# A change to a kernel

A Trainium2 kernel in raw Bass for eight cores. Each change is traced through the code before it is run; then its result is given, and at the end why.

## The inputs

From the reference program:

~~~python
kernel_name = 'mk_macaron_d2_jaxref_r8_62f761'
~~~

The reference program's inputs, by name, type and shape, before any split over the cores:

~~~text
L0_attn_x: float32 [4, 512, 128]
L0_attn_qkv_w: float32 [3072, 128]
L0_attn_out_w: float32 [128, 1024]
L0_attn_bias_p: float32 [16, 1, 1]
L0_attn_bias_a: float32 [16, 1, 1]
L0_attn_rope_freqs: float32 [32]
L0_ffn_gate_w: float32 [32, 128]
L0_ffn_gate_b: float32 [32]
L0_ffn_w1: float32 [32, 129, 512]
L0_ffn_w2: float32 [32, 513, 128]
L1_attn_Wq: float32 [128, 128]
L1_attn_Wk: float32 [128, 128]
L1_attn_Wv: float32 [128, 128]
L1_attn_Wo: float32 [128, 128]
L1_ffn_w_gate: float32 [352, 128]
L1_ffn_w_up: float32 [352, 128]
L1_ffn_w_down: float32 [128, 352]
~~~

## The kernel

This version passes the check below. Parts that the changes do not touch are left out, as marked.

~~~python
import math
from contextlib import ExitStack
import numpy as np
import concourse.bass as bass
from concourse import mybir
F32 = mybir.dt.float32
I32 = mybir.dt.int32
F32R = mybir.dt.float32r
ALU = mybir.AluOpType
ACT = mybir.ActivationFunctionType
AX = mybir.AxisListType
NCORES = 8
P = 128
B, S, D = 4, 512, 128
TB = S // P
TO = TB // 2
SO = TO * P
OWN = ((0, 3), (1, 2))
KEYS = (2 * P, 4 * P)
E, H1 = 32, 512
NJ = 4
NR = E // NJ
NC1 = H1 // P
LN_EPS = 1e-5
I4, BLK = 352, 16
I4P = 384
GR = 88
BIG = 3.0e38
WIN = S + 3 * P
NU = 8
SLOPES = [2.0 ** (-0.5 * (h + 1)) for h in range(16)]
def at(e, sem, value):
    if value <= 0:
        return
    e.wait_ge(sem, value)
class Chain:
    def __init__(self, e, sem):
        self.e, self.sem, self.n = e, sem, 0
    def __call__(self, ins):
        ins.then_inc(self.sem, 1)
        self.n += 1
        self.e.wait_ge(self.sem, self.n)
def build(nc, a, out):
    ctx = ExitStack()
    with ctx:
        def sb(name, shape, dt=F32):
            return ctx.enter_context(nc.sbuf_tensor(name, shape, dt))
        def sem(name):
            return ctx.enter_context(nc.semaphore(name))
# ... lines 50 to 58 left out
        wd = sb("wd", [P, 3, D])
        ident = sb("ident", [P, P])
        wo0 = sb("wo0", [P, 8, D])
        wqkv = sb("wqkv", [P, 8, 3, P])
# ... lines 63 to 71 left out
        CT = gat[:, 2, :].rearrange("p (t m) -> p t m", t=TB)
        scr = sb("scr", [P, 6, 512])
        SS = sb("SS", [P, 2, S])
        qcos = sb("qcos", [P, S])
        RB = sb("RB", [P, TB, P])
# ... lines 77 to 95 left out
        PS = ctx.enter_context(nc.psum_tensor("PS", [P, 8, 512], F32))
        phase1, phase2 = ExitStack(), ExitStack()
        def own(stack, name, shape, dt=F32):
            return stack.enter_context(nc.sbuf_tensor(name, shape, dt))
# ... lines 100 to 115 left out
        QS0, KH0, KL0 = (QS0_even, QS0_odd), (KH0_even, KH0_odd), (KL0_even, KL0_odd)
        EARLY_V = 4
        def V0(n):
            v = W1[:, 16 * WIN + n * S:16 * WIN + (n + 1) * S] if n < EARLY_V else gat[:, 0, :]
            return v.rearrange("p (k m) -> p k m", k=4)
        LOW = (low_bits[:, 0, :], low_bits[:, 1, :])
        COSP = (qcos[:, :], kcs[:, 0, :])
        SINP = (gat[:, 3, :], kcs[:, 1, :])
        HIGH = (scr[:, 5, :], gat[:, 1, :])
        OT = gat[:, 2, :]
        PP = scr[:, 0:4, :]
        RS = scr[:, 4, :]
        phase2.close()
        PT1 = own(phase2, "PT1", [P, 2, 4, 4, SO])
        V1 = own(phase2, "V1", [P, TB, D])
        RB1 = own(phase2, "RB1", [P, TO, P])
        K4 = own(phase2, "K4", [P, 4, S], F32R)
        Q4 = own(phase2, "Q4", [P, 4, SO])
        wo1 = own(phase2, "wo1", [P, 4, D])
        wqk1 = own(phase2, "wqk1", [P, 2, 4, P])
        wv1 = own(phase2, "wv1", [P, D])
        phase2.close()
        phase1.close()
        QP1 = own(phase1, "QP1", [P, 4, 4, SO], F32R)
        SS1 = own(phase1, "SS1", [P, 3, S])
        VS1 = own(phase1, "VS1", [P, 4, 4, 4, 32])
        q_xs, q_m, q_e = (own(phase1, n, [P, 2, 2 * I4]) for n in ("q_xs", "q_m", "q_e"))
        q_sc, q_ri = (own(phase1, n, [P, 2, 2 * I4 // BLK]) for n in ("q_sc", "q_ri"))
        f_sg, f_h = (own(phase1, n, [P, 2, 2, I4]) for n in ("f_sg", "f_h"))
        f_hq = own(phase1, "f_hq", [P, 2, 2, I4P])
        f_hT = own(phase1, "f_hT", [P, 2, 2, 3, P])
        phase1.close()
        s_bar = sem("stage_ended")
        s_dve, s_pool = sem("dve_own"), sem("pool_own")
        s_ldx, s_ldc = sem("x_loaded"), sem("constants_loaded")
        s_ldd, s_ldg = sem("fp4_down_loaded"), [sem(f"fp4_{n}_loaded") for n in ("gate", "up")]
        s_ldb, s_ldq = sem("expert_biases_loaded"), sem("wqkv_loaded")
        s_ldo = sem("wo0_loaded")
        s_w1 = [sem(f"w1_experts{g}_loaded") for g in range(NR)]
        s_w2 = [sem(f"w2_experts{g}_loaded") for g in range(NR)]
        s_ld1 = sem("attn1_weights_loaded")
        s_idt, s_io, s_hmk, s_zer, s_sl1 = (sem("ident_ready"), sem("iotas_ready"), sem("head_mask_ready"), sem("masks_zeroed"),
                                            sem("sel1_ready"))
        s_d1, s_dm = sem("key_minus_query_ready"), sem("causal_tables_ready")
        s_gwz, s_gw = sem("gate_pads_zeroed"), sem("gate_ready")
        s_st, s_ln, s_std, s_xn = sem("stats_ready"), sem("variance_ready"), sem("std_ready"), sem("xn_ready")
        s_tp, s_xT = sem("xT_in_psum"), sem("xT_ready")
        s_lg, s_nm, s_ex, s_C = sem("logits_ready"), sem("logit_max_ready"), sem("logit_exp_ready"), sem("C_ready")
        s_ctp, s_CT, s_mps, s_mT = sem("CT_in_psum"), sem("CT_ready"), sem("merged_in_psum"), sem("merged_ready")
        s_h, s_hg, s_htp, s_hT = sem("hidden_in_psum"), sem("hidden_ready"), sem("hiddenT_in_psum"), sem("hiddenT_ready")
        s_ops, s_o, s_y0 = sem("expert_out_in_psum"), sem("expert_out_ready"), sem("moe_y_in_psum")
        s_log, s_tab = sem("distance_logs_ready"), sem("distance_tables_ready")
        s_wq, s_wtp, s_wcp = sem("fp4_weights_quantised"), sem("fp4_weights_in_psum"), sem("fp4_weights_ready")
        s_trig, s_trg = sem("angles_ready"), sem("trig_ready")
        s_fxt, s_fxT = sem("fp4_xT_in_psum"), sem("fp4_xT_ready")
        s_q1, s_qx, s_qh = sem("h0_scaled"), sem("quantised_x_ready"), [sem(f"quantised_h{p}_ready") for p in range(2)]
        s_ga, s_up, s_sg, s_hm, s_tph, s_hqT, s_dn = (sem("gate_in_psum"), sem("up_in_psum"), sem("silu_ready"), sem("h_ready"), sem("hqT_in_psum"),
                                                sem("hqT_ready"), sem("down_in_psum"))
        s_eps, s_wo1z, s_xTo = sem("eps_ready"), sem("wo1_zeroed"), sem("own_xT_ready")
        s_fin, s_out = sem("out_tiles_ready"), sem("out_stored")
        block = ctx.enter_context(nc.Block())
        def end_stage(e):
            e.drain().then_inc(s_bar, 1)
        def wait_stage(e, k):
            at(e, s_bar, 5 * k)
        def barrier(e, k):
            end_stage(e)
            wait_stage(e, k)
        XN_BEFORE = (0, 4, 8, 12, 16, 20)
        def ln_dve(e, ch, l, src, tiles):
            ln_stats(e, ch, l, src, tiles)
            ln_apply(e, src, range(tiles))
        def ln_stats(e, ch, l, src, tiles):
            for t in range(tiles):
                last = e.bn_stats(st[:, t, :], src[:, t, :])
            last.then_inc(s_st, 1)
            e.wait_ge(s_st, l + 1)
            for t in range(tiles):
                last = e.bn_aggr(mv[:, t, :], st[:, t, :])
            last.then_inc(s_ln, 1)
            e.wait_ge(s_std, l + 1)
            ch(e.reciprocal(rstd[:, 0:tiles], std[:, 0:tiles]))
        def ln_apply(e, src, tiles):
            for t in tiles:
                e.tensor_scalar(xn[:, t, :], src[:, t, :], mv[:, t, 0:1], rstd[:, t:t + 1], ALU.subtract, ALU.mult).then_inc(s_xn, 1)
        def ln_table(e, l):
            e.activation(warm[:, l:l + 1], eps[:, 0:1], ACT.Sqrt)
        def ln_act(e, l, tiles):
            e.wait_ge(s_ln, l + 1)
            e.activation(std[:, 0:tiles], mv[:, 0:tiles, 1], ACT.Sqrt, bias=eps[:, 0:1]).then_inc(s_std, 1)
            e.activation(warm[:, 6 + l:7 + l], eps[:, 0:1], ACT.Silu if l in (3, 5) else ACT.Exp)
            wait_stage(e, l)
        def keep_warm(e, bank, count):
            for _ in range(count):
                e.matmul(PS[:, bank, 0:P], ident[:, :], ident[:, :], start=True, stop=True)
        def xt_pe(e, l, k):
            for t in range(TB):
                e.wait_ge(s_xn, XN_BEFORE[l] + t + 1)
                last = e.transpose(PS[:, 0, t * P:(t + 1) * P], xn[:, t, :], ident[:, :])
            last.then_inc(s_tp, 1)
        def xt_act(e, k):
            e.wait_ge(s_tp, k + 1)
            e.activation(xT[:, :], PS[:, 0, :], ACT.Copy).then_inc(s_xT, 1)
        WARM_LN, WARM_COPY, WARM_TOP8, WARM_QUANT, WARM_H = 8, 4, 14, (22, 14), (18, 10)
        def moe_pe(e, r, k):
            if r == 1:
                keep_warm(e, 2, WARM_LN)
            xt_pe(e, 2 * r, k)
            if r == 0:
                e.wait_ge(s_gw, 1)
            else:
                keep_warm(e, 2, WARM_COPY)
            e.wait_ge(s_xT, k + 1)
            e.matmul(PS[:, 4, :], gwTp[:, :], xT[:, :], start=True, stop=True).then_inc(s_lg, 1)
            if r == 0:
                e.wait_ge(s_ldb, 16)
                e.wait_ge(s_sl1, 1)
            e.matmul(PS[:, 1, :], sel1[:, :], b1p, start=True, stop=False, skip_group_check=True)
            e.matmul(PS[:, 3, 0:D], sel1[:, :], b2p, start=True, stop=False, skip_group_check=True)
            if r == 1:
                keep_warm(e, 2, WARM_TOP8)
            e.wait_ge(s_C, r + 1)
            for t in range(TB):
                last = e.transpose(PS[:, 5, t * P:(t + 1) * P], prob[:, t * P:(t + 1) * P], ident[:, :])
            last.then_inc(s_ctp, 1)
            keep_warm(e, 2, WARM_COPY)
            e.wait_ge(s_CT, r + 1)
            for t in range(TB):
                last = e.matmul(PS[:, 6, 0:P], xn[:, t, :], CT[:, t, :], start=(t == 0), stop=(t == TB - 1))
            last.then_inc(s_mps, 1)
            e.wait_ge(s_mT, r + 1)
            for g in range(NR):
                e.wait_ge(s_w1[g], 16 * (r + 1))
                for j in range(NJ):
                    last = e.matmul(PS[32 * j:32 * j + NR, 1, :], mTm[:, j, NR * g:NR * g + NR], w1_sb[:, NJ * g + j, :],
                                    start=False, stop=(g == NR - 1), skip_group_check=True)
            last.then_inc(s_h, 1)
            e.wait_ge(s_hg, r + 1)
            for c in range(NC1):
                last = e.transpose(PS[:, 2, c * P:(c + 1) * P], hsb[:, c::NC1], ident[:, :])
            last.then_inc(s_htp, 1)
            e.wait_ge(s_hT, r + 1)
            for g in range(NR):
                if r == 0 and g >= NR // 2:
                    keep_warm(e, 7, WARM_COPY)
                e.wait_ge(s_w2[g], 16 * (r + 1))
                for c in range(NC1):
                    for j in range(NJ):
                        last = e.matmul(PS[32 * j:32 * j + NR, 3, 0:D], hTm[:, c, j, NR * g:NR * g + NR],
                                        w2_sb[:, NJ * g + j, c, :], start=False, stop=(g == NR - 1 and c == NC1 - 1),
                                        skip_group_check=True)
            last.then_inc(s_ops, 1)
            e.wait_ge(s_o, r + 1)
            for t in range(TB):
                last = e.matmul(PS[:, 7, t * P:(t + 1) * P], prob[:, t * P:(t + 1) * P], o_sb[:, :], start=True, stop=True,
                                skip_group_check=True)
            last.then_inc(s_y0, 1)
            if r == 1:
                prep_pe(e)
        def moe_act(e, r, k):
            ln_act(e, 2 * r, TB)
            xt_act(e, k)
            e.wait_ge(s_nm, r + 1)
            e.activation(expl, prob, ACT.Exp, bias=col[:, 0:1], accum_out=col[:, 1:2]).then_inc(s_ex, 1)
            e.wait_ge(s_ctp, r + 1)
            e.activation(gat[:, 2, :], PS[:, 5, :], ACT.Copy).then_inc(s_CT, 1)
            if r == 0:
                prep_act(e)
            e.wait_ge(s_h, r + 1)
            e.activation(hsb, PS[:, 1, :], ACT.Gelu).then_inc(s_hg, 1)
            if r == 0:
                e.wait_ge(s_pc, 1)
                e.wait_ge(s_abs, 1)
                for h in range(16):
                    e.activation(T0[:, h, :], dist[:, :], ACT.Ln, bias=1.0, scale=acol[:, h:h + 1]).then_inc(s_log, 1)
            e.wait_ge(s_ops, r + 1)
            e.activation(o_sb[:, :], PS[:, 3, 0:D], ACT.Copy).then_inc(s_o, 1)
            ln_table(e, 2 * r + 1)
            if r == 1:
                prep_copies(e)
        s_pc, s_abs = sem("attn0_bias_scales_ready"), sem("distances_ready")
        def table(e, h):
            e.wait_ge(s_log, h + 1)
            e.tensor_scalar(T0[:, h, :], T0[:, h, :], pcol[:, h:h + 1], None, ALU.mult).then_inc(s_tab, 1)
        def moe_dve(e, ch, r):
            ln_dve(e, ch, 2 * r, x, TB)
            wait_stage(e, 2 * r)
            if r == 0:
                e.wait_ge(s_ldc, 16)
                e.wait_ge(s_gwz, 1)
                e.tensor_copy(gwTp[:, :].rearrange("p (j b) -> p j b", j=NJ)[:, :, 0:NR],
                              gwT.rearrange("p (r j) -> p j r", j=NJ)).then_inc(s_gw, 1)
            else:
                e.memset(wdraw_p[:, I4:], 0.0)
                e.wait_ge(s_ldd, 16)
                weight_scale(e, ch, *down_weight())
# ... lines 312 to 349 left out
        MAGIC = 1.5 * 2.0 ** 22
        def quant_scale(e, ch, src, sc, ri):
            ch(e.tensor_reduce(sc, src, AX.X, ALU.max, apply_absolute_value=True))
            ch(e.tensor_scalar(sc, sc, 1.0 / 6.0, 1e-12, ALU.mult, ALU.max))
            ch(e.reciprocal(ri, sc))
        def quant_magic(e, ch, src, ri, xs, ex, m):
            ch(e.scalar_tensor_tensor(xs, src, 1.0 - 2.0 ** -22, ri, ALU.mult, ALU.mult))
            ch(e.tensor_scalar(ex, xs.bitcast(I32), 0x7F800000, None, ALU.bitwise_and))
            return e.tensor_scalar(m, ex.bitcast(F32), 1.0, MAGIC, ALU.max, ALU.mult)
        def bc(sc, nb):
            return sc.unsqueeze(2).broadcast_to([sc.shape[0], nb, BLK])
        def blocks(v):
            return v.rearrange("p (n k) -> p n k", k=BLK)
        def weight_operands(rows, nb):
            n = nb * BLK
            return q8_sc[0:rows, 0:nb], q8_ri[0:rows, 0:nb], q8_xs[0:rows, 0:n], q8_e[0:rows, 0:n], q8_m[0:rows, 0:n]
        def weight_scale(e, ch, w, rows, nb):
            sc, ri, xs, ex, m = weight_operands(rows, nb)
            quant_scale(e, ch, blocks(w), sc, ri)
            ch(quant_magic(e, ch, blocks(w), bc(ri, nb), blocks(xs), blocks(ex.bitcast(I32)), blocks(m)))
        def weight_round(e, ch, w, rows, nb):
            sc, ri, xs, ex, m = weight_operands(rows, nb)
            ch(e.tensor_tensor(xs, xs, m, ALU.add))
            ch(e.tensor_tensor(xs, xs, m, ALU.subtract))
            e.tensor_tensor(blocks(w), blocks(xs), bc(sc, nb), ALU.mult).then_inc(s_wq, 1)
        def gate_up(half):
            return wraw[0:GR, 4 * half:4 * half + 4, :].rearrange("p j d -> p (j d)"), GR, 4 * D // BLK
        def down_weight():
            return wdraw, P, I4 // BLK
# ... lines 379 to 384 left out
        UT = (TB // 2, TO // 2)
        def q_operands(r, kind, p):
            nt = UT[r]
            if kind == "x":
                src = dst = blocks(xn[:, nt * p:nt * p + nt, :].rearrange("p t d -> p (t d)"))
                n = nt * D
            else:
                src = blocks(f_h[:, p, 0:nt, :].rearrange("p t i -> p (t i)"))
                dst = f_hq[:, p, 0:nt, 0:I4].rearrange("p t (n k) -> p t n k", k=BLK)
                n = nt * I4
            return src, dst, [v[:, p, 0:n] for v in (q_xs, q_e, q_m)], [v[:, p, 0:n // BLK] for v in (q_sc, q_ri)]
# ... lines 396 to 408 left out
        def banks(r, p, first):
            return slice(first, first + 2) if UT[r] == 2 else slice(first + p, first + p + 1)
        def h_tile(r, p, k):
            return TB * r + UT[r] * p + k
        def h_parts(r, p, k):
            return r + 1 if p == 0 else UT[0] * r + k + 1
        def fp4_pe(e, r):
            nt = UT[r]
            def gate_up(p):
# ... lines 418 to 420 left out
                for k in range(nt):
                    last = e.transpose(PS[:, 0, k * P:(k + 1) * P], xn[:, nt * p + k, :], ident[:, :])
                last.then_inc(s_fxt, 1)
                if p == 0:
                    keep_warm(e, 6, WARM_COPY - 1)
                e.wait_ge(s_fxT, n + 1)
                at(e, s_hm, n if nt == 2 else 2 * r)
                for bank, half, sem in ((2, 0, s_ga), (4, I4, s_up)):
                    for k in range(nt):
                        t = nt * p + k
                        last = e.matmul(PS[:, banks(r, p, bank).start + k, 0:I4], xT[:, t * P:(t + 1) * P], wgu[:, half:half + I4],
                                        start=True, stop=True)
                    last.then_inc(sem, 1)
            def down(p):
                for k in range(nt):
                    i = h_tile(r, p, k)
                    e.wait_ge(s_qh[p], h_parts(r, p, k))
                    at(e, s_hqT, i - 1 if nt == 2 else TB)
                    for c in range(3):
                        last = e.transpose(PS[:, banks(r, p, 6).start + k, c * P:(c + 1) * P], f_hq[:, p, k, c * P:(c + 1) * P],
                                           ident[:, :])
                    last.then_inc(s_tph, 1)
                keep_warm(e, 1 - p, 2)
                for k in range(nt):
                    e.wait_ge(s_hqT, h_tile(r, p, k) + 1)
                    for c in range(3):
                        last = e.matmul(PS[:, 1 - p, k * D:(k + 1) * D], f_hT[:, p, k, c, :], wd[:, c, :],
                                        start=(c == 0), stop=(c == 2), skip_group_check=True)
                last.then_inc(s_dn, 1)
            keep_warm(e, 6, WARM_QUANT[r])
            for p in range(2):
                gate_up(p)
            keep_warm(e, 6, WARM_H[r])
            for p in range(2):
                down(p)
        def fp4_act(e, r, l):
            nt = UT[r]
            ln_act(e, l, 2 * nt)
            for p in range(2):
                n = 2 * r + p
                e.wait_ge(s_fxt, n + 1)
                e.activation(xT[:, nt * p * P:nt * (p + 1) * P], PS[:, 0, 0:nt * P], ACT.Copy).then_inc(s_fxT, 1)
                e.wait_ge(s_ga, n + 1)
                e.activation(f_sg[:, p, 0:nt, :], PS[:, banks(r, p, 2), 0:I4], ACT.Silu).then_inc(s_sg, 1)
            for p in range(2):
                for k in range(nt):
                    e.wait_ge(s_tph, h_tile(r, p, k) + 1)
                    e.activation(f_hT[:, p, k, :, :].rearrange("p c m -> p (c m)"), PS[:, banks(r, p, 6).start + k, 0:I4P], ACT.Copy)\
                        .then_inc(s_hqT, 1)
            if r == 0:
                ln_table(e, 4)
        def fp4_dve(e, ch, r, l, src_x):
            nt = UT[r]
            def scale(kind, p):
                src, dst, (xs, ex, mm), (sc, ri) = q_operands(r, kind, p)
                quant_scale(e, ch, src, sc, ri)
                return quant_magic(e, ch, src, bc(ri, sc.shape[-1]), blocks(xs), blocks(ex.bitcast(I32)), blocks(mm))
            ln_stats(e, ch, l, src_x, 2 * nt)
            wait_stage(e, l)
            if r == 0:
                e.memset(f_hq[:, :, :, I4:I4P], 0.0)
            for p in range(2):
                ln_apply(e, src_x, range(nt * p, nt * p + nt))
                e.wait_ge(s_xn, XN_BEFORE[l] + nt * (p + 1))
                ch(scale("x", p))
                quant_round(e, ch, r, "x", p)
            for p in range(2):
                n = 2 * r + p
                e.wait_ge(s_sg, n + 1)
                e.wait_ge(s_up, n + 1)
                e.tensor_tensor(f_h[:, p, 0:nt, :], f_sg[:, p, 0:nt, :], PS[:, banks(r, p, 4), 0:I4], ALU.mult).then_inc(s_hm, 1)
                e.wait_ge(s_hm, n + 1)
                if p == 0:
                    scale("h", p).then_inc(s_q1, 1)
                else:
                    ch(scale("h", p))
                    quant_round(e, ch, r, "h", p)
            for p in range(2):
                e.wait_ge(s_dn, 2 * r + p + 1)
                xv = src_x[:, nt * p:nt * p + nt, :].rearrange("p t d -> p (t d)")
                last = e.scalar_tensor_tensor(xv, PS[:, 1 - p, 0:nt * D], 0.5, xv, ALU.mult, ALU.add)
                if r == 0:
                    ch(last)
                else:
                    last.then_inc(s_fin, 1)
        def fp4_pool(e, ch, r):
            e.wait_ge(s_q1, r + 1)
            quant_round(e, ch, r, "h", 0)
        BOTH = ("scores_in_psum", "scores_ready", "exp_ready", "recip_ready", "recip_spread", "probsT_in_psum",
                "probsT_ready", "rsum_in_psum", "rsum_ready", "v_ready", "out_in_psum", "outT_ready", "y_in_psum")
        ONLY = (("q_in_psum", "k_in_psum", "v_in_psum", "q_rotated", "k_rotated", "q_ready", "k_ready", "q_high", "k_high",
                 "q_low", "k_low", "q_stacked", "k_stacked", "first_q0_masked", "first_q1_masked"),
                ("q_in_psum", "k_in_psum", "v_in_psum", "all_v_ready", "q_high", "k_high", "q_low", "k_low", "q_masked",
                 "probsT_ready_dve"))
        QK = ("q", "k")
        STACKED = (4 * 16, 8 * 16)
        names = {(w, n): sem(f"a{w}_{n}") for w in (0, 1) for n in BOTH + ONLY[w]}
        def g_(w, n):
            return names[(w, n)]
        HB = (2, 4)
        NB = (8, 4)
        QT = (TB, TO)
        def width(w, u):
            return S if w == 0 else KEYS[u % TO]
        def v_bank(n):
            return (2, 3, 6, 7)[n] if n < EARLY_V else 4
        PV_AT, RSUMS_AT, RSUMS_COPY_AT, OUT_AT, Y_AT = (3, 4, 5, 6), 5, 6, 0, 2
        T_LAG, EVAC_LAG = 1, 2
        PT = ((PT0_even, PT0_odd), (PT1[:, 0], PT1[:, 1]))
        LAST = tuple((((0, n // 2, 6), (n // 2, n, 4))) for n in (S, SO))
        RBW = (RB, RB1)
        DVE_EVAC = ((), (1, 5))
        def qk1_bank(n, k):
            if k == 0:
                half = (0, 0, SO, SO)[n]
                return PS[:, (5, 6, 6, 5)[n], half:half + SO]
            return PS[:, (4, 2, 4, 7)[n], :]
        def score_bank(w, U):
            return U % 2 if w == 0 or U < NU else (0, 1, 4)[U % 3]
        def wait_evac(e, w, U):
            if U < 0:
                return
            n, u = divmod(U, NU)
            late = DVE_EVAC[w]
            if u in late:
                e.wait_ge(g_(w, "probsT_ready_dve"), n * len(late) + late.index(u) + 1)
            else:
                e.wait_ge(g_(w, "probsT_ready"), n * (NU - len(late)) + sum(v not in late for v in range(u + 1)))
        def evac(e, w, n, u):
            e.wait_ge(g_(w, "probsT_in_psum"), n * NU + u + 1)
            at(e, g_(w, "out_in_psum"), n - 1)
            h, qt = u // QT[w], u % QT[w]
            nk = width(w, u) // P
            dst = PT[w][n % 2][:, h, 0:nk, qt * P:(qt + 1) * P]
            src = PS[:, 2 + u % 2, 0:nk * P].rearrange("p (k m) -> p k m", k=nk)
            if u in DVE_EVAC[w]:
                e.tensor_copy(dst, src).then_inc(g_(w, "probsT_ready_dve"), 1)
            else:
                e.activation(dst, src, ACT.Copy).then_inc(g_(w, "probsT_ready"), 1)
        def wait_stacked(e, k, n):
            at(e, g_(0, QK[k] + "_stacked"), n * STACKED[k])
        K_FIRST = PT0_odd[:, 0, 0, :]
        def q_first(h):
            return PT0_odd[:, 0, 1 + h, :]
        def att_pe(e, w):
            def scores(n, u):
                U = n * NU + u
                bank = score_bank(w, U)
                if w == 1 and U == NU:
                    e.wait_ge(g_(1, "k_low"), 3)
                else:
                    at(e, g_(w, "scores_ready"), U - 1 if w == 0 or U < NU else U - 2)
                h, qt = u // QT[w], u % QT[w]
                q0 = qt * P
                if w == 0 and n == 0:
                    if u == 0:
                        e.wait_ge(g_(0, "k_ready"), 1)
                    if qt == 0:
                        e.wait_ge(g_(0, ("first_q0_masked", "first_q1_masked")[h]), 1)
                    last = e.matmul(PS[:, bank, :], q_first(h)[:, q0:q0 + P], K_FIRST, start=True, stop=True)
                elif w == 0:
                    if u == 0:
                        for k in range(2):
                            wait_stacked(e, k, n)
                    lhs = QS0[n % 2][:, h, q0:q0 + P]
                    e.matmul(PS[:, bank, :], lhs, KH0[n % 2][:, h, :], start=True, stop=False)
                    last = e.matmul(PS[:, bank, :], lhs, KL0[n % 2][:, h, :], start=False, stop=True)
                else:
                    if n == 0 or u == 0:
                        e.wait_ge(g_(1, "q_masked"), h + 1 if n == 0 else 4 + n)
                    wd_ = width(1, u)
                    last = e.matmul(PS[:, bank, 0:wd_], QP1[:, n, h, q0:q0 + P], K4[:, n, 0:wd_], start=True, stop=True)
                last.then_inc(g_(w, "scores_in_psum"), 1)
            def proj(n, k):
                if k == 0:
                    at(e, g_(0, "v_ready"), n - 2)
                else:
                    at(e, g_(0, "rsum_ready"), n - 3)
                at(e, g_(0, QK[k] + "_rotated"), n)
                e.matmul(PS[:, 4 + k, :], wqkv[:, n, k, :], xT[:, :], start=True, stop=True).then_inc(g_(0, QK[k] + "_in_psum"), 1)
            def v_proj(n):
                if n >= EARLY_V:
                    e.wait_ge(g_(0, "q_rotated"), min(n + 3, NB[0]))
                for t in range(TB):
                    last = e.matmul(PS[:, v_bank(n), t * P:(t + 1) * P], xT[:, t * P:(t + 1) * P], wqkv[:, n, 2, :], start=True, stop=True,
                                    skip_group_check=True)
                last.then_inc(g_(0, "v_in_psum"), 1)
            def proj1(n, k):
                if (n, k) in ((2, 1), (3, 0)):
                    e.wait_ge(g_(1, QK[k] + "_low"), 1)
                rhs = (xTo, xT)[k]
                e.matmul(qk1_bank(n, k), wqk1[:, k, n, :], rhs[:, :], start=True, stop=True)\
                    .then_inc(g_(1, QK[k] + "_in_psum"), 1)
            def probs_t(n, u):
                U = n * NU + u
                e.wait_ge(g_(w, "exp_ready"), U + 1)
                wait_evac(e, w, U - 2)
                for k in range(width(w, u) // P):
                    last = e.transpose(PS[:, 2 + u % 2, k * P:(k + 1) * P], PP[:, u % 4, k * P:(k + 1) * P], ident[:, :])
                last.then_inc(g_(w, "probsT_in_psum"), 1)
            def pv(n, k):
                if k == 0:
                    wait_evac(e, w, (n + 1) * NU - 1)
                    if DVE_EVAC[w]:
                        wait_evac(e, w, n * NU + DVE_EVAC[w][-1])
                    e.wait_ge(g_(w, "v_ready"), n + 1)
                    at(e, g_(w, "outT_ready"), n)
                    if (w, n) == (1, 0):
                        e.wait_ge(g_(1, "q_low"), 3)
                M = P // HB[w]
                q0, q1 = (0, S) if w == 0 else (0 if k * P < KEYS[0] else P, SO)
                for h in range(HB[w]):
                    lhs = V0(n)[:, k, M * h:M * h + M] if w == 0 else VS1[:, n, k, h, :]
                    last = e.matmul(PS[M * h:M * h + M, 6, q0:q1], lhs, PT[w][n % 2][:, h, k, q0:q1],
                                    start=(k == 0), stop=(k == 3), skip_group_check=True)
                if k == 3:
                    last.then_inc(g_(w, "out_in_psum"), 1)
            def rsums(n):
                e.wait_ge(g_(w, "recip_spread"), n + 1)
                at(e, g_(w, "rsum_ready"), n)
                if w == 0:
                    e.wait_ge(g_(0, "k_rotated"), min(n + 4, NB[0]))
                else:
                    e.wait_ge(g_(1, "q_low"), 4)
                for t in range(QT[w]):
                    last = e.transpose(PS[:, 5, t * P:(t + 1) * P], RBW[w][:, t, :], ident[:, :])
                last.then_inc(g_(w, "rsum_in_psum"), 1)
            def y(n):
                e.wait_ge(g_(w, "outT_ready"), n + 1)
                if (w, n) == (1, 0):
                    e.wait_ge(g_(1, "k_low"), 4)
                y_tiles(n, range(QT[w]))
            def y_tiles(n, tiles):
                rhs = wo1[:, n, :] if w == 1 else wo0[:, n, :]
                for t in tiles:
                    last = e.matmul(PS[:, 7, t * P:(t + 1) * P], OT[:, t * P:(t + 1) * P], rhs,
                                    start=(n == 0 and t == 0), stop=(n == NB[w] - 1), skip_group_check=True)
                last.then_inc(g_(w, "y_in_psum"), 1)
            N = NB[w]
            if w == 0:
                keep_warm(e, 7, 10)
                xt_pe(e, 1, 1)
                keep_warm(e, 7, WARM_COPY)
                e.wait_ge(s_ldq, 16)
                e.wait_ge(s_xT, 2)
                proj(0, 1)
                proj(0, 0)
                v_proj(0)
                v_proj(1)
                proj(1, 1)
                v_proj(2)
                v_proj(3)
                proj(1, 0)
            else:
                keep_warm(e, 7, WARM_LN)
                xt_pe(e, 4, 3)
                keep_warm(e, 7, WARM_COPY)
                e.wait_ge(s_ld1, 16 * 6)
                e.wait_ge(s_xT, 4)
                proj1(0, 1)
                e.wait_ge(s_xTo, 1)
                proj1(0, 0)
                proj1(1, 1)
                proj1(1, 0)
                proj1(2, 0)
                for t in range(TB):
                    last = e.matmul(PS[:, 3, t * P:(t + 1) * P], xT[:, t * P:(t + 1) * P], wv1[:, :], start=True, stop=True,
                                    skip_group_check=True)
                last.then_inc(g_(1, "v_in_psum"), 1)
                proj1(3, 1)
            scores(0, 0)
            scores(0, 1)
            done = 2
            if w == 0:
                e.wait_ge(g_(0, "v_ready"), EARLY_V)
                e.wait_ge(s_ldo, 16)
            else:
                proj1(2, 1)
                proj1(3, 0)
                e.wait_ge(g_(1, "k_low"), 2)
                e.wait_ge(g_(1, "all_v_ready"), 1)
            for n in range(N):
                for u in range(NU):
                    ahead = n * NU + u + (3 if w == 1 and n * NU + u >= NU - 2 else 2)
                    while done <= min(ahead, N * NU - 1):
                        scores(done // NU, done % NU)
                        done += 1
                    if w == 0:
                        if u in (0, 2) and n + 2 < N:
                            proj(n + 2, 1 if u == 0 else 0)
                        if u == 7 and n >= EARLY_V:
                            v_proj(n)
                    if n >= 1 and u in PV_AT:
                        pv(n - 1, PV_AT.index(u))
                    if n >= 1 and u == RSUMS_AT:
                        rsums(n - 1)
                    if n >= 2 and u == Y_AT:
                        y(n - 2)
                    if u >= T_LAG:
                        probs_t(n, u - T_LAG)
                    elif n >= 1:
                        probs_t(n - 1, NU + u - T_LAG)
            for u in range(NU - T_LAG, NU):
                probs_t(N - 1, u)
            y(N - 2)
            for i, (q0, q1, bank) in enumerate(LAST[w]):
                for u in (max(v for v in range(NU) if v % QT[w] < q1 // P), *DVE_EVAC[w]):
                    wait_evac(e, w, (N - 1) * NU + u)
                e.wait_ge(g_(w, "v_ready"), N)
                e.wait_ge(g_(w, "outT_ready"), N - 1)
                M = P // HB[w]
                nk = TB if w == 0 else KEYS[i] // P
                for k in range(nk):
                    for h in range(HB[w]):
                        lhs = V0(N - 1)[:, k, M * h:M * h + M] if w == 0 else VS1[:, N - 1, k, h, :]
                        last = e.matmul(PS[M * h:M * h + M, bank, 0:q1 - q0], lhs, PT[w][(N - 1) % 2][:, h, k, q0:q1],
                                        start=(k == 0), stop=(k == nk - 1), skip_group_check=True)
                last.then_inc(g_(w, "out_in_psum"), 1)
                if i == 0:
                    rsums(N - 1)
            for i, (q0, q1, bank) in enumerate(LAST[w]):
                e.wait_ge(g_(w, "outT_ready"), N + i)
                y_tiles(N - 1, range(q0 // P, q1 // P))
        SCALED = (2, 3)
        def scaled_buffer(w):
            return lambda U: (SS, SS1)[w][:, U % SCALED[w], :]
        def att_act(e, w):
            N = NB[w]
            scaled = scaled_buffer(w)
            def exps(n, u):
                U = n * NU + u
                e.wait_ge(g_(w, "scores_ready"), U + 1)
                at(e, g_(w, "probsT_in_psum"), U - 3)
                wd_ = width(w, u)
                e.activation(PP[:, u % 4, 0:wd_], scaled(U)[:, 0:wd_], ACT.Exp, bias=nmax[:, u % 4:u % 4 + 1],
                             scale=-1.0, accum_out=sums[:, u % 4:u % 4 + 1]).then_inc(g_(w, "exp_ready"), 1)
            def rsums(n):
                e.wait_ge(g_(w, "rsum_in_psum"), n + 1)
                at(e, g_(w, "outT_ready"), n)
                e.activation(RS[:, 0:QT[w] * P], PS[:, 5, 0:QT[w] * P], ACT.Copy).then_inc(g_(w, "rsum_ready"), 1)
            def v_copy(n):
                if n > EARLY_V:
                    e.wait_ge(g_(0, "out_in_psum"), n)
                e.wait_ge(g_(0, "v_in_psum"), n + 1)
                e.activation(V0(n).rearrange("p k m -> p (k m)"), PS[:, v_bank(n), :], ACT.Copy).then_inc(g_(0, "v_ready"), 1)
            def high(n, k):
                e.wait_ge(g_(0, QK[k] + "_ready"), n + 1)
                wait_stacked(e, k, n - 1)
                if k == 1:
                    at(e, g_(0, "scores_in_psum"), (n - 1) * NU)
                e.activation(HIGH[k].bitcast(F32R), COSP[k], ACT.Copy).then_inc(g_(0, QK[k] + "_high"), 1)
            def high1(n, k):
                e.wait_ge(g_(1, QK[k] + "_in_psum"), (1, 3, 3, 4)[n] if k == 0 else (1, 2, 4, 4)[n])
                if k == 0:
                    if n == 2:
                        e.wait_ge(g_(1, "q_low"), 2)
                    e.activation(Q4[:, n, :].bitcast(F32R), qk1_bank(n, 0), ACT.Copy, scale=qscale[:, n:n + 1])\
                        .then_inc(g_(1, "q_high"), 1)
                else:
                    e.activation(K4[:, n, :], qk1_bank(n, 1), ACT.Copy).then_inc(g_(1, "k_high"), 1)
            if w == 0:
                xt_act(e, 1)
                v_copy(0)
                v_copy(1)
                e.wait_ge(g_(0, "q_ready"), 1)
                e.activation(q_first(1), COSP[0], ACT.Copy, scale=parity[:, 1:2]).then_inc(g_(0, "first_q1_masked"), 1)
                v_copy(2)
                v_copy(3)
                high(1, 1)
            else:
                xt_act(e, 3)
                for n, k in ((0, 1), (0, 0), (1, 1)):
                    high1(n, k)
                e.wait_ge(g_(1, "v_in_psum"), 1)
                e.activation(V1[:, :, :].rearrange("p t m -> p (t m)"), PS[:, 3, :], ACT.Copy).then_inc(g_(1, "all_v_ready"), 1)
                high1(1, 0)
            for n in range(N):
                for u in range(NU):
                    exps(n, u)
                    m, v = divmod(n * NU + u - EVAC_LAG, NU)
                    if m >= 0 and v not in DVE_EVAC[w]:
                        evac(e, w, m, v)
                    if w == 1 and n == 0 and u in (1, 2, 4, 5):
                        high1(2 + u // 4, (u - 1) % 3)
                    if u == RSUMS_COPY_AT and n >= 1:
                        rsums(n - 1)
                    if w == 0:
                        if u == 0 and n > EARLY_V:
                            v_copy(n - 1)
                        for m, k in {0: {2: ((1, 0),), 5: ((2, 1),)}, 1: {0: ((2, 0),), 5: ((3, 1),), 7: ((3, 0),)}}\
                                .get(n, {5: ((n + 2, 1),), 7: ((n + 2, 0),)}).get(u, ()):
                            if m < N:
                                high(m, k)
            for u in range(NU - EVAC_LAG, NU):
                evac(e, w, N - 1, u)
                if w == 0 and u == NU - 2:
                    v_copy(N - 1)
            rsums(N - 1)
        def add(e, n, k):
            e.wait_ge(g_(0, QK[k] + "_rotated"), n + 1)
            e.tensor_tensor(K_FIRST if (n, k) == (0, 1) else COSP[k], COSP[k], SINP[k], ALU.add).then_inc(g_(0, QK[k] + "_ready"), 1)
        def low(e, n, k):
            e.wait_ge(g_(0, QK[k] + "_high"), n)
            wait_stacked(e, k, n - 1)
            e.tensor_tensor(LOW[k], COSP[k], HIGH[k], ALU.subtract).then_inc(g_(0, QK[k] + "_low"), 1)
        def att_dve(e, ch, w):
            N = NB[w]
            ns = SCALED[w]
            scaled = scaled_buffer(w)
            def recip(n, u):
                e.reciprocal(rsum[:, n % 2, u:u + 1], sums[:, u % 4:u % 4 + 1]).then_inc(g_(w, "recip_ready"), 1)
            def step(n, u):
                U = n * NU + u
# ... lines 834 to 849 left out
            def out_t(n):
                e.wait_ge(g_(w, "out_in_psum"), n + 1)
                e.wait_ge(g_(w, "rsum_ready"), n + 1)
                at(e, g_(w, "y_in_psum"), n)
                wd_ = QT[w] * P
                e.tensor_tensor(OT[:, 0:wd_], PS[:, 6, 0:wd_], RS[:, 0:wd_], ALU.mult).then_inc(g_(w, "outT_ready"), 1)
            def rope(n, k, part):
                if part == 0:
                    e.wait_ge(g_(0, QK[k] + "_in_psum"), n + 1)
                    if (n, k) == (1, 0):
                        e.wait_ge(g_(0, "first_q1_masked"), 1)
                    at(e, g_(0, QK[k] + "_low"), n - 1)
                    e.tensor_tensor(COSP[k], PS[:, 4 + k, :], cosT[:, :], ALU.mult)
                elif part == 1:
                    e.tensor_tensor(SINP[k][0:64, :], PS[64:128, 4 + k, :], sinT[64:128, :], ALU.mult)
                else:
                    e.tensor_tensor(SINP[k][64:128, :], PS[0:64, 4 + k, :], sinT[0:64, :], ALU.mult)\
                        .then_inc(g_(0, QK[k] + "_rotated"), 1)
            def low1(n, k):
                e.wait_ge(g_(1, QK[k] + "_high"), n + 1)
                if k == 1:
                    e.tensor_tensor(K4[64:128, n, :], qk1_bank(n, 1)[64:128, :], K4[64:128, n, :].bitcast(F32), ALU.subtract)\
                        .then_inc(g_(1, "k_low"), 1)
                else:
                    for r0 in (32, 96):
                        last = e.scalar_tensor_tensor(Q4[r0:r0 + 32, n, :], qk1_bank(n, 0)[r0:r0 + 32, :], qscale[r0:r0 + 32, n:n + 1],
                                                      Q4[r0:r0 + 32, n, :], ALU.mult, ALU.subtract)
                    last.then_inc(g_(1, "q_low"), 1)
            def mask_first():
                e.wait_ge(g_(1, "q_low"), 1)
                for h in range(4):
                    e.tensor_scalar(QP1[:, 0, h, :], Q4[:, 0, :], hmask4[:, h:h + 1], None, ALU.mult).then_inc(g_(1, "q_masked"), 1)
# ... lines 882 to 903 left out
            for n in range(N):
                for u in range(NU):
                    step(n, u)
                    if w == 0:
                        if n == 0 and u < 2:
                            for part in ((0,), (1, 2))[u]:
                                rope(1, 0, part)
# ... lines 911 to 914 left out
                    if w == 1:
                        split = {0: (1, 1), 1: (1, 0), 2: (2, 0), 3: (2, 1), 5: (3, 0), 6: (3, 1)}
                        if n == 0 and u in split:
                            low1(*split[u])
                    m, v = divmod(n * NU + u - ns, NU)
                    if m >= 0 and v in DVE_EVAC[w]:
                        evac(e, w, m, v)
                    if u == OUT_AT and n >= 2:
                        out_t(n - 2)
            for v in DVE_EVAC[w]:
# ... lines 925 to 929 left out
            out_t(N - 2)
            for i, (q0, q1, bank) in enumerate(LAST[w]):
                e.wait_ge(g_(w, "out_in_psum"), N + i)
                e.wait_ge(g_(w, "rsum_ready"), N)
                e.wait_ge(g_(w, "y_in_psum"), N - 1)
                e.tensor_tensor(OT[:, q0:q1], PS[:, bank, 0:q1 - q0], RS[:, q0:q1], ALU.mult).then_inc(g_(w, "outT_ready"), 1)
            if w == 1:
                ch(e.tensor_scalar(xo[:, :, :], x[:, 1:3, :], mine[:, 1:2], None, ALU.mult))
# ... lines 938 to 942 left out
        def att_pool(e, ch, w):
            N = NB[w]
            def spread(n):
                e.wait_ge(g_(w, "recip_ready"), (n + 1) * NU)
                at(e, g_(w, "rsum_in_psum"), n)
                shape = [P, QT[w], HB[w], P // HB[w]]
                e.tensor_tensor(RBW[w][:, :, :].rearrange("p t (h m) -> p t h m", h=HB[w]),
                                rsum[:, n % 2, 0:NU].rearrange("p (h t) -> p t h", t=QT[w]).unsqueeze(3).broadcast_to(shape),
                                one[:, 0:1].unsqueeze(2).unsqueeze(3).broadcast_to(shape), ALU.mult).then_inc(g_(w, "recip_spread"), 1)
            def masks(n):
                e.wait_ge(g_(1, "q_low"), n + 1)
                shape = [P, 4, SO]
                e.tensor_tensor(QP1[:, n, :, :], Q4[:, n, :].unsqueeze(1).broadcast_to(shape),
                                hmask4[:, :].unsqueeze(2).broadcast_to(shape), ALU.mult).then_inc(g_(1, "q_masked"), 1)
# ... lines 957 to 979 left out
        def stacks(e, n, k, part):
            src = (HIGH[k], LOW[k])[part]
            e.wait_ge(g_(0, QK[k] + ("_high", "_low")[part]), n)
            for h in range(2):
                if k == 0:
                    p0 = 64 * part
                    e.dma_start(QS0[n % 2][p0:p0 + 64, h, :].bitcast(F32), src[h::2, :]).then_inc(g_(0, "q_stacked"), 16)
                else:
                    dst = (KH0, KL0)[part][n % 2]
                    for c in (0, 64):
                        e.dma_start(dst[c:c + 64, h, :].bitcast(F32), src[h::2, :]).then_inc(g_(0, "k_stacked"), 16)
        def att0_sp(e):
            done = 0
            for n in range(1, NB[0]):
# ... lines 994 to 996 left out
                heads = 2 * (n - 2)
                while done < NR - 2 and (done + 1) * NJ * H1 <= heads * WIN:
                    e.wait_ge(g_(0, "scores_ready"), heads * TB)
                    w1_load(e, done)
# ... lines 1001 to 1029 left out
        def fp4_load(e, half):
            e.dma_start(wraw[0:GR, 4 * half:4 * half + 4, :], a["wgu"][half].rearrange("(j p) d -> p j d", p=GR)).then_inc(s_ldg[half], 16)
        def w1_load(e, g):
            n = NJ * H1
            e.dma_start(W1[:, n * g:n * (g + 1)], a["w1"][g]).then_inc(s_w1[g], 16)
        def w2_load(e, g):
            n = NJ * NC1 * D
            e.dma_start(W2[:, n * g:n * (g + 1)], a["w2"][g]).then_inc(s_w2[g], 16)
        def consts_pool(e, ch):
            ch(e.memset(ident[:, :], 0.0))
            e.affine_select(out=ident[:, :], in_=ident[:, :], compare_op=ALU.not_equal, fill=1.0, base=0,
                            pattern=[[-1, P]], channel_multiplier=1).then_inc(s_idt, 1)
            e.memset(mTm[:, :, :], 0.0).then_inc(s_zer, 1)
# ... lines 1043 to 1045 left out
            e.tensor_copy(sel1[:, :].rearrange("p (j b) -> p j b", j=NJ)[:, :, 0:NR],
                          ident[0:E, 0:E].rearrange("p (r j) -> p j r", j=NJ)).then_inc(s_sl1, 1)
            e.iota(cosT[:, :], [[1, S]], base=0, channel_multiplier=0, allow_small_or_imprecise_dtypes=True).then_inc(s_io, 1)
            ch(e.iota(dist[:, :], [[1, WIN]], base=-3 * P, channel_multiplier=-1, allow_small_or_imprecise_dtypes=True))
            for c in range(2):
                e.affine_select(out=d1[:, c, :], in_=dist[:, c * WIN // 2:(c + 1) * WIN // 2], compare_op=ALU.is_ge, fill=-1e30,
# ... lines 1052 to 1058 left out
        TWO_PI = 2.0 * math.pi
# ... lines 1060 to 1062 left out
        RND = 1.5 * 2.0 ** 23
        def prep_tables(e, ch):
# ... lines 1065 to 1083 left out
            for h in range(2):
                ch(e.tensor_reduce(parity[:, h:h + 1], ident[:, h::2], AX.X, ALU.add))
            e.wait_ge(s_d1, 2)
            def window(start, w):
                cut = WIN // 2
                if start < cut < start + w:
                    return [(0, cut - start, d1[:, 0, start:cut]), (cut - start, w, d1[:, 1, 0:start + w - cut])]
                c = start // cut
                return [(0, w, d1[:, c, start - c * cut:start - c * cut + w])]
# ... lines 1093 to 1102 left out
        def prep_copies(e):
            for i, (bank, dst) in enumerate(((6, wd[:, :, :].rearrange("p c m -> p (c m)")), (2, wgu[:, I4:]), (1, wgu[:, 0:I4]))):
                e.wait_ge(s_wtp, i + 1)
                e.activation(dst, PS[:, bank, 0:dst.shape[-1]], ACT.Copy).then_inc(s_wcp, 1)
        def prep_act(e):
            e.wait_ge(s_d1, 2)
            e.activation(dist[:, :], dist[:, :], ACT.Abs).then_inc(s_abs, 1)
            e.wait_ge(s_trig, 1)
            e.activation(cosT[:, :], scr[:, 0, :], ACT.Sin).then_inc(s_trg, 1)
            e.activation(sinT[:, :], scr[:, 2, :], ACT.Sin).then_inc(s_trg, 1)
        def prep_pe(e):
            e.wait_ge(s_wq, 1)
            for c in range(3):
                last = e.transpose(PS[:, 6, c * P:(c + 1) * P], wdraw_p[:, c * P:(c + 1) * P], ident[:, :])
            last.then_inc(s_wtp, 1)
            for half, bank in ((1, 2), (0, 1)):
                e.wait_ge(s_wq, 3 - half)
                for j in range(4):
                    last = e.transpose(PS[:, bank, j * GR:(j + 1) * GR], wraw[0:GR, 4 * half + j, :], ident[0:GR, 0:GR])
                last.then_inc(s_wtp, 1)
        @block.sync
# ... lines 1124 to 1214 left out
def kernel(**inputs):
# ... lines 1216 to 1224 left out
    wqk1 = _np.stack([_np.tile(t[w].reshape(D, 4, 1, 32), (1, 1, 4, 1)).reshape(D, 4, P) for w in ("L1_attn_Wq", "L1_attn_Wk")])
# ... lines 1226 to 1238 left out
    cst = _np.concatenate([
        t["L0_ffn_gate_w"].T, _np.zeros((P, 2), _np.float32),
        _np.tile(t["L0_attn_bias_a"].reshape(1, 16), (P, 1)), _np.tile(t["L0_attn_bias_p"].reshape(1, 16), (P, 1)),
        qscale, _np.tile(_np.repeat(t["L0_attn_rope_freqs"], 2), 2).reshape(P, 1), gate_b.reshape(P, 1)], axis=1)
# ... lines 1243 to 1249 left out
    aps = {k[3:]: nc.dram_tensor(k, v.shape, _mybir.dt.from_np(v.dtype), kind="ExternalInput").ap() for k, v in maps[0].items()}
    out = nc.dram_tensor("out", (TO, P, D), F32, kind="ExternalOutput").ap()
# ... lines 1252 to 1259 left out
~~~

## The check

Each version is built for the chip and then run in the instruction-level simulator with its race detector on. The run must end, and the outputs must be finite and agree with the reference within bounds. A version can fail by a data race, a semaphore race, a deadlock, NaN or inf, wrong values, a read of memory that it has not written, or a refusal by the build. The simulator fills memory that was never written with NaN and refuses most reads of bytes that still belong to an earlier tile.

## Change 1, to the kernel above

~~~diff
--- before.py
+++ after.py
@@ -205,9 +205,9 @@
             e.activation(std[:, 0:tiles], mv[:, 0:tiles, 1], ACT.Sqrt, bias=eps[:, 0:1]).then_inc(s_std, 1)
             e.activation(warm[:, 6 + l:7 + l], eps[:, 0:1], ACT.Silu if l in (3, 5) else ACT.Exp)
             wait_stage(e, l)
-        def keep_warm(e, bank, count):
+        def keep_warm(e, bank, count, at_col=0):
             for _ in range(count):
-                e.matmul(PS[:, bank, 0:P], ident[:, :], ident[:, :], start=True, stop=True)
+                e.matmul(PS[:, bank, at_col:at_col + P], ident[:, :], ident[:, :], start=True, stop=True)
         def xt_pe(e, l, k):
             for t in range(TB):
                 e.wait_ge(s_xn, XN_BEFORE[l] + t + 1)
@@ -216,7 +216,7 @@
         def xt_act(e, k):
             e.wait_ge(s_tp, k + 1)
             e.activation(xT[:, :], PS[:, 0, :], ACT.Copy).then_inc(s_xT, 1)
-        WARM_LN, WARM_COPY, WARM_TOP8, WARM_QUANT, WARM_H = 8, 4, 14, (22, 14), (18, 10)
+        WARM_LN, WARM_COPY, WARM_TOP8, WARM_QUANT, WARM_H, WARM_STEP = 8, 4, 14, (22, 14), (28, 10), 3
         def moe_pe(e, r, k):
             if r == 1:
                 keep_warm(e, 2, WARM_LN)
@@ -524,7 +524,7 @@
             return S if w == 0 else KEYS[u % TO]
         def v_bank(n):
             return (2, 3, 6, 7)[n] if n < EARLY_V else 4
-        PV_AT, RSUMS_AT, RSUMS_COPY_AT, OUT_AT, Y_AT = (3, 4, 5, 6), 5, 6, 0, 2
+        PV_AT, RSUMS_AT, RSUMS_COPY_AT, OUT_AT, Y_AT = (3, 3, 6, 6), 5, 6, 0, 2
         T_LAG, EVAC_LAG = 1, 2
         PT = ((PT0_even, PT0_odd), (PT1[:, 0], PT1[:, 1]))
         LAST = tuple((((0, n // 2, 6), (n // 2, n, 4))) for n in (S, SO))
@@ -710,12 +710,15 @@
                             proj(n + 2, 1 if u == 0 else 0)
                         if u == 7 and n >= EARLY_V:
                             v_proj(n)
-                    if n >= 1 and u in PV_AT:
-                        pv(n - 1, PV_AT.index(u))
+                    for k in range(4):
+                        if n >= 1 and u == PV_AT[k]:
+                            pv(n - 1, k)
                     if n >= 1 and u == RSUMS_AT:
                         rsums(n - 1)
                     if n >= 2 and u == Y_AT:
                         y(n - 2)
+                    if w == 1 and n == 0:
+                        keep_warm(e, 2, WARM_STEP, at_col=3 * P)
                     if u >= T_LAG:
                         probs_t(n, u - T_LAG)
                     elif n >= 1:
~~~

### Trace

1. The hunks in order.
 - `keep_warm` gains `at_col=0`, and its output becomes `PS[:, bank, at_col:at_col + P]`. Operands are still `ident`.
 - `WARM_H` goes from (18, 10) to (28, 10) (bank 6 in `fp4_pe`), and `WARM_STEP = 3` is new.
 - `PV_AT` goes from (3, 4, 5, 6) to (3, 3, 6, 6), which moves bank 6 matmuls of `pv` in both attentions.
 - The test around `pv` becomes a loop over k = 0..3 comparing `u == PV_AT[k]`.
 - For w = 1, n = 0, each u of 0..7 now issues `keep_warm(e, 2, WARM_STEP, at_col=3 * P)`: bank 2, columns 384..511, 128 partitions, placed before `probs_t`. No semaphore is added.

2. `keep_warm` signature and bounds. Every printed old call passes two arguments after `e`, so `at_col` is 0 and the address is unchanged. The new call covers columns 384 to 512 of a 512-column bank, which ends exactly at the bank's end. The operands are [128, 128] fp32 in SBUF, written long before. This is legal.

3. `WARM_H[0]` = 28. `keep_warm(e, 6, WARM_H[r])` stands after both `gate_up` calls and before `down`. Ten more matmuls go to the same columns, between the same waits of PE's own queue. Any access to bank 6 that was ordered against the first 18 is ordered the same way against the next 10, since no wait lies between them, and the later readers wait for `s_tph`, which is incremented after them. Only time is added.

4. `PV_AT` and the loop. With `PV_AT[0] == PV_AT[1] == 3`, trip u = 3 runs `pv(n-1, 0)` then `pv(n-1, 1)`. At u = 6 it runs k = 2 and k = 3. The old `PV_AT.index(u)` would return only 0 and 2 here, but the new loop visits all four, so no k is lost. `start=(k == 0)` comes first and `out_in_psum` is incremented at k = 3, still at u = 6.
 Can something write bank 6 between k = 1 and k = 2? At u = 4 and 5, PE issues scores (banks 0, 1, and for later w = 1 units 4), `probs_t` (banks 2 and 3) and `rsums` (bank 5). The w = 0 projections go to banks 4 and 5, and `v_proj` runs at u = 7 into bank 4. None touches bank 6, so the accumulation stays whole.

5. Waits of `pv`. All sit under `k == 0`, still at u = 3: `wait_evac(e, w, (n + 1) * NU - 1)`, the DVE evacuation wait, `v_ready`, `outT_ready`, and `q_low` for (1, 0). Step k = 1 now follows at once, in PE order after those waits. k = 2 moved from u = 5 to 6, after `rsums`, which waits for `recip_spread` and `rsum_ready`. Does that make a cycle? `spread(n-1)` needs `recip_ready` for the finished unit group. `rsums` stood before `pv` k = 3 in the old code too, so `out_in_psum` depended on it already. No new cycle arises from moving k = 2.

6. The new `keep_warm` at u = 0, w = 1. Bank 2 earlier held `qk1_bank(1, 1)`, read by ACT in `high1(1, 1)` and by DVE in `low1(1, 1)`. PE waits `e.wait_ge(g_(1, "k_low"), 2)` before the loop. DVE's `low1(1, 1)` is issued at its u = 0 step as `split[0]`, and it itself waits for `k_high` 2. The printed `k_low` waits fit a first increment for n = 0, although that line is left out. So the first write to bank 2 comes after those readers. The u = 1 call precedes `probs_t(0, 0)`, so no evacuation has begun there either.

7. Columns used by `probs_t` in bank 2 for w = 1. `PS[:, 2 + u % 2, ...]` is bank 2 for even u, and `width(1, u) = KEYS[u % 2]` gives 256 for even u. Transposes fill columns 0..255, so 384..511 overlap no probability bytes. `start=True` clears written-bits over the whole bank but not data. Transposes do not accumulate onto earlier contents, so values survive.

8. Disjoint columns are not the whole question: which engine reads bank 2 while PE writes it? `evac(e, 1, 0, 0)` on ACT waits `probsT_in_psum` ≥ 1, then reads `PS[:, 2, 0:256]` on all 128 partitions. `DVE_EVAC[1]` is (1, 5), so even units 0, 2, 4, 6 are all evacuated by ACT from bank 2, incrementing `probsT_ready`.

9. PE order by hand, w = 1, n = 0.
 - u = 1: keep_warm, then `probs_t(0, 0)`, with `probsT_in_psum` = 1.
 - u = 2: `scores(0, 4)` waits `scores_ready` ≥ 3, then three matmuls into bank 2, then `probs_t(0, 1)` with `wait_evac` of U = -1, which returns at once.
 - u = 3: `scores(0, 5)` waits `scores_ready` ≥ 4, then three matmuls into bank 2, then `probs_t(0, 2)`, whose `wait_evac(e, w, 0)` waits `probsT_ready` ≥ 1.
 The first PE wait that covers the evacuation of unit 0 therefore comes after the bank 2 matmuls of both u = 2 and u = 3.

10. ACT side: at its u = 2 it issues `exps(0, 2)` (waits `scores_ready` ≥ 3), then `evac(0, 0)`. Could `scores_ready` order them indirectly? It is produced by the scaling step on the left-out lines of `step`, fed by the score matmuls. Passing 3 or 4 concerns units up to 3. On ACT's side, `exps` of units 0, 1 and 2 precede the evacuation. Nothing printed makes the scores of units 2 or 3 wait for `probsT_ready`. In the other direction, the evacuation waits only for the transposes at u = 1, not for the matmuls at u = 2 or 3. After `scores_ready` = 3 both engines are released together, so an overlap is also close in time.

11. The middle and last trips repeat it. At u = 4, PE has passed `wait_evac` for unit 0 and issued unit 2's transposes. The matmuls at u = 4 and 5 precede `wait_evac(2)` in `probs_t(0, 4)` at u = 5. At u = 6 and 7 the same holds for unit 4. So unordered pairs exist for three evacuations.

12. Does sharing only the bank matter? The Trainium skill on PSUM states that two engines accessing one bank × quadrant at once collide, even at disjoint columns, reads included, and that ordering must be by bank rather than by address. The code guards this itself: `high1` waits for `q_in_psum` 3 before reading the half of bank 6 beside another projection, and ACT waits `q_low` 2 before sharing that bank with DVE. The new matmuls have no such guard.

13. Weighing: the signature, `WARM_H` and `PV_AT` close without a fault. The in-loop `keep_warm` leaves PE writes in bank 2 unordered with ACT's reads of the same bank and partitions, first at unit 0 against the matmuls of u = 2 and u = 3. No byte is overwritten, so wrong values would not come first, and no wait was added that could hang. The forecast is a PSUM bank conflict reported as a data race.

Verdict before the run: it fails with a data race (chance of passing: 7 in 100).

### Result

The version failed with a data race.

~~~text
PsumBankConflict: PSUM bank conflict (core 0): Activation READ(PS) and the earlier PE WRITE(PS) both use PSUM bank 2, partitions 0-31, and nothing orders them: the earlier instruction is PE instruction #1142 and engine Activation is only synchronized with PE instructions through #1138.
Prior Instruction I-2709 :  PE Matmult out=[dt.float32@PS_set+1408:[[4096, 128], [1, 128]]] in=[dt.float32@ident_set:[[128, 128], [1, 128]], dt.float32@ident_set:[[128, 128], [1, 128]]] start_tensor_calc=True stop_tensor_calc=True tile_size=(128, 128) tile_position=(0, 0) 
Current Instruction I-983 : ACT Activation wait:S[a1_probsT_in_psum]>=1 out=[dt.float32@PT1_set:[[8192, 128], [256, 2], [1, 128]]] in=[dt.float32@PS_set+1024:[[4096, 128], [1, 256]], 0, 1, 0] func=ActivationFunctionType.Copy  update:S[a1_probsT_ready]++1
~~~

## Trying a fix

Steps 9 and 10 found this. PE #1142 writes `PS_set+1408`, bank 2 column 384; ACT I-983 waits only for `a1_probsT_in_psum` >= 1, covering PE #1138. The repair here orders warming after the last evacuation of the bank it writes; choosing the next transpose bank also avoids waiting on the newest unit.

~~~diff
--- before.py
+++ after.py
@@ -719,5 +719,6 @@
                         y(n - 2)
                     if w == 1 and n == 0:
-                        keep_warm(e, 2, WARM_STEP, at_col=3 * P)
+                        wait_evac(e, w, u - T_LAG - 2)
+                        keep_warm(e, 2 + (u - T_LAG) % 2, WARM_STEP, at_col=3 * P)
                     if u >= T_LAG:
                         probs_t(n, u - T_LAG)
~~~

Trip u warms the bank that `probs_t(0, u - 1)` fills next, after the evacuation of unit u - 3, its last user. Later evacuations wait for transposes behind the warming in PE's order. Trip 0 uses bank 3, already guarded by `all_v_ready`. The same evacuation wait already stood in `probs_t`, with no PE work that it needs between, so no cycle arises. A small risk remains in left-out lines and in the moved `pv` steps. Chance of passing: 93 in 100.

The patched version passed the check.

The pass confirms that the order added around warming satisfies the detector; it does not test the `pv` steps alone, and the patched version was not run on a chip. The patch cures the fault, keeping every warm matmul; even trips move to bank 3, and from trip 3 warming waits for an evacuation. The forecast's "unit u - 3, its last user" starts at trip 3: `g_(1, "k_low"), 2` guards trip 1, and trip 2 has nothing new to wait for.

## Why change 1 failed

The Trainium skill on PSUM gives the rule: accesses by two engines to one bank and quadrant need an order, even at disjoint columns. Before the change, `wait_evac(e, w, U - 2)` in `probs_t` stood ahead of the only PE writes to that bank inside the loop.

On a chip an actual overlap raises `PSUM_COLLISION`, and the skill says colliding reads mostly get wrong data (not run).

The trace in hindsight. The forecast was right. Steps 8 to 10 decided it, and they hold.

Recounted: scores waits 3 and 4 at u = 2 and 3, `probsT_ready` ≥ 1 at u = 3, and three evacuations (units 0, 2, 4).

Step 6 rests partly on a left-out line for the first `k_low` increment. Step 10 relies on left-out lines of `step` showing no back-dependence; the message settles that for unit 0 against the matmuls of u = 2. Step 7's claim that transposes never accumulate is in the skill for 1- and 2-byte elements, while these are fp32; the failure did not turn on it. The patch does lean on it: in bank 3 the odd units' transposes fill columns 384 to 511 after the warming wrote them, and the pass shows only that the simulator takes them as overwriting. Units 2 and 4 were not run to a report of their own. The patched version keeps the `PV_AT` and `WARM_H` changes, so its pass bears out that neither fails this check there.

To carry over. When filler matmuls are added to a PSUM bank and quadrant that another engine evacuates, check that something, directly or through other waits, orders them after that evacuation and before the next one; choosing unused columns of the bank does not help.
